# Startup and first convolution pass reworked: layernorm statistics interleaved by row group, router logits packed into one PSUM bank, first-pass combination work shared with GpSimd, and conv matmuls issued chunk by chunk

A Trainium2 kernel in raw Bass for eight cores, reviewed for correctness before it was run.

## The reference

~~~python
import numpy as np
import jax
import jax.numpy as jnp
def _softmax(x, axis=-1):
    return jax.nn.softmax(x, axis=axis)
def _gelu(x):
    return jax.nn.gelu(x, approximate=True)
def _silu(x):
    return jax.nn.silu(x)
def _sigmoid(x):
    return jax.nn.sigmoid(x)
def _layernorm(x, axis=-1, eps=1e-5):
    m = jnp.mean(x, axis=axis, keepdims=True)
    v = jnp.var(x, axis=axis, keepdims=True)
    return (x - m) / jnp.sqrt(v + eps)
def _scatter_add(tgt, idx, src, axis=0):
    return tgt.at[idx].add(src)
def _segment_sum(src, seg, n):
    return jax.ops.segment_sum(src, seg, n)
kernel_name = 'mk_recurrent_d1_jaxref_4096_7d1c74'
def setup_inputs(seed: int = 0):
    np.random.seed(seed)
    _w = jnp.asarray
    def _L0_attn_setup():
        import jax, jax.numpy as jnp
        import numpy as np
        from jax import lax
        BLOCK_LEN = 128
        NEG_INF = -1000000000.0
        key = jax.random.key(seed)
        ks = jax.random.split(key, 8)
        N, L, Dm = (2, 8192, 4096)
        W, H, dh = (1024, 16, 64)
        s = lambda fan: 1.0 / np.sqrt(fan)
        return {'inputs': jax.random.normal(ks[0], (N, L, Dm), jnp.float32), 'conv_w': jax.random.normal(ks[1], (3, Dm, 3 * W), jnp.float32) * s(3 * Dm), 'conv_b': jnp.zeros((3 * W,), jnp.float32), 'wq': jax.random.normal(ks[2], (W, H, dh), jnp.float32) * s(W), 'bq': jnp.zeros((H, dh), jnp.float32), 'wk': jax.random.normal(ks[3], (W, H, dh), jnp.float32) * s(W), 'bk': jnp.zeros((H, dh), jnp.float32), 'wv': jax.random.normal(ks[4], (W, H, dh), jnp.float32) * s(W), 'bv': jnp.zeros((H, dh), jnp.float32), 'wo': jax.random.normal(ks[5], (H, dh, W), jnp.float32) * s(H * dh), 'bo': jnp.zeros((W,), jnp.float32), 'proj_w': jax.random.normal(ks[6], (W, Dm), jnp.float32) * s(W), 'proj_b': jnp.zeros((Dm,), jnp.float32)}
    _L0_attn_in = _L0_attn_setup()
    def _L0_ffn_setup():
        import jax, jax.numpy as jnp
        import numpy as np
        K_TOP = 8
        key = jax.random.key(seed)
        k1, k2, k3 = jax.random.split(key, 3)
        B, S, H, E = (4, 4096, 4096, 64)
        hidden_states = jax.random.normal(k1, (B, S, H), dtype=jnp.float32)
        router_weight = jax.random.normal(k2, (E, H), dtype=jnp.float32)
        router_bias = jnp.zeros((E,), dtype=jnp.float32)
        expert_bias = jax.random.normal(k3, (E, H), dtype=jnp.float32) * 0.1
        return {'hidden_states': hidden_states, 'router_weight': router_weight, 'router_bias': router_bias, 'expert_bias': expert_bias}
    _L0_ffn_in = _L0_ffn_setup()
    _d = {
        "L0_attn_inputs": _L0_attn_in["inputs"],
        "L0_attn_conv_w": _L0_attn_in["conv_w"],
        "L0_attn_conv_b": _L0_attn_in["conv_b"],
        "L0_attn_wq": _L0_attn_in["wq"],
        "L0_attn_bq": _L0_attn_in["bq"],
        "L0_attn_wk": _L0_attn_in["wk"],
        "L0_attn_bk": _L0_attn_in["bk"],
        "L0_attn_wv": _L0_attn_in["wv"],
        "L0_attn_bv": _L0_attn_in["bv"],
        "L0_attn_wo": _L0_attn_in["wo"],
        "L0_attn_bo": _L0_attn_in["bo"],
        "L0_attn_proj_w": _L0_attn_in["proj_w"],
        "L0_attn_proj_b": _L0_attn_in["proj_b"],
        "L0_ffn_router_weight": _L0_ffn_in["router_weight"],
        "L0_ffn_router_bias": _L0_ffn_in["router_bias"],
        "L0_ffn_expert_bias": _L0_ffn_in["expert_bias"],
    }
    _x0 = _d["L0_attn_inputs"]
    _d["L0_attn_inputs"] = jax.random.normal(jax.random.fold_in(jax.random.key(seed), 1), (2, 4096, 4096), dtype=_x0.dtype)
    del _x0
    return _d
def reference(L0_attn_inputs, L0_attn_conv_w, L0_attn_conv_b, L0_attn_wq, L0_attn_bq, L0_attn_wk, L0_attn_bk, L0_attn_wv, L0_attn_bv, L0_attn_wo, L0_attn_bo, L0_attn_proj_w, L0_attn_proj_b, L0_ffn_router_weight, L0_ffn_router_bias, L0_ffn_expert_bias):
    def _L0_attn_ref(inputs, conv_w, conv_b, wq, bq, wk, bk, wv, bv, wo, bo, proj_w, proj_b):
        import jax, jax.numpy as jnp
        import numpy as np
        from jax import lax
        BLOCK_LEN = 128
        NEG_INF = -1000000000.0
        N, L, Dm = inputs.shape
        x = lax.conv_general_dilated(inputs, conv_w, window_strides=(1,), padding='SAME', dimension_numbers=('NWC', 'WIO', 'NWC')) + conv_b
        q, k, v = jnp.split(x, 3, axis=-1)
        W_ = q.shape[-1]
        nb = L // BLOCK_LEN
        q = q.reshape(N * nb, BLOCK_LEN, W_)
        k = k.reshape(N * nb, BLOCK_LEN, W_)
        v = v.reshape(N * nb, BLOCK_LEN, W_)
        dh = wq.shape[-1]
        qh = jnp.einsum('btd,dhe->bthe', q, wq) + bq
        kh = jnp.einsum('btd,dhe->bthe', k, wk) + bk
        vh = jnp.einsum('btd,dhe->bthe', v, wv) + bv
        scale = 1.0 / jnp.sqrt(jnp.asarray(dh, qh.dtype))
        scores = jnp.einsum('bqhe,bkhe->bhqk', qh * scale, kh)
        causal = jnp.tril(jnp.ones((BLOCK_LEN, BLOCK_LEN), bool))
        scores = jnp.where(causal, scores, NEG_INF)
        p = jax.nn.softmax(scores, axis=-1)
        o = jnp.einsum('bhqk,bkhe->bqhe', p, vh)
        o = jnp.einsum('bqhe,hed->bqd', o, wo) + bo
        o = o.reshape(N, L, W_)
        return o @ proj_w + proj_b
    def _L0_ffn_ref(hidden_states, router_weight, router_bias, expert_bias):
        import jax, jax.numpy as jnp
        import numpy as np
        K_TOP = 8
        B, S, H = hidden_states.shape
        E = router_weight.shape[0]
        T = B * S
        flat = hidden_states.reshape(T, H)
        logits = jnp.einsum('th,eh->te', flat, router_weight) + router_bias
        scores = jax.nn.softmax(logits, axis=-1)
        topk_w, topk_idx = jax.lax.top_k(scores, K_TOP)
        w_sum = topk_w.sum(axis=-1, keepdims=True)
        w_dense = jnp.zeros((T, E), dtype=scores.dtype).at[jnp.arange(T)[:, None], topk_idx].add(topk_w)
        bias_mix = jnp.einsum('te,eh->th', w_dense, expert_bias)
        out = flat * w_sum + bias_mix
        return out.reshape(B, S, H)
    x = L0_attn_inputs
    xn = _layernorm(x, axis=-1)
    s = _L0_attn_ref(xn, L0_attn_conv_w, L0_attn_conv_b, L0_attn_wq, L0_attn_bq, L0_attn_wk, L0_attn_bk, L0_attn_wv, L0_attn_bv, L0_attn_wo, L0_attn_bo, L0_attn_proj_w, L0_attn_proj_b)
    g = _silu(_L0_ffn_ref(xn, L0_ffn_router_weight, L0_ffn_router_bias, L0_ffn_expert_bias))
    x = x + s * g
    return x
~~~

## The kernel before

This version passed the check below.

~~~python
import contextlib
import numpy as np
import concourse.bass as bass
import concourse.mybir as mybir
from concourse.bass_utils import run_bass_kernel_spmd
F32 = mybir.dt.float32
BF16 = mybir.dt.bfloat16
AF = mybir.ActivationFunctionType
ALU = mybir.AluOpType
AX = mybir.AxisListType
D = 4096
NCH = 32
EPS = 1e-5
NF = 3
NU = 3
LOOK = 2
UNITS = 8
B_V = 0
B_F = 131072
B_U = B_F + NF * 6144
B_CV = B_U + NU * 4096
CVR = 9
B_KH = B_CV + CVR * 2048
B_TA = B_KH + 16384
B_TB = B_TA + 2048
B_ST = B_TB + 2048
AL_BYTES = B_ST + 4096
class Sem:
    def __init__(self, es, nc, name):
        self.h = es.enter_context(nc.semaphore(name))
        self.n = 0
class Eng:
    def __init__(self, sem):
        self.sem = sem
        self.ops = []
        self.got = {}
    def wait(self, *toks):
        for t in toks:
            if t is None:
                continue
            s, v = t
            if self.got.get(s.h.name, 0) >= v:
                continue
            self.got[s.h.name] = v
            self.ops.append(lambda e, s=s, v=v: e.wait_ge(s.h, v))
    def do(self, f, *toks, tok=False):
        self.wait(*toks)
        if not tok:
            self.ops.append(f)
            return None
        self.sem.n += 1
        self.ops.append(lambda e: f(e).then_inc(self.sem.h, 1))
        return (self.sem, self.sem.n)
    def dma(self, sem, out, in_, *toks):
        self.wait(*toks)
        sem.n += 16
        self.ops.append(lambda e: e.dma_start(out=out, in_=in_).then_inc(sem.h, 16))
        return (sem, sem.n)
    def run(self, e):
        for f in self.ops:
            f(e)
def build_program():
    nc = bass.Bass("TRN2", target_bir_lowering=False)
    def din(name, shape):
        return nc.dram_tensor(name, shape, F32, kind="ExternalInput").ap()
    d_x = din("x", [8, 128, D])
    d_xe = din("xe", [2, D])
    d_cw = din("cw", [24, 8, 128, 1536])
    d_wq = din("wq", [8, 128, 1024])
    d_wk = din("wk", [8, 128, 1024])
    d_wv = din("wv", [1024, 1024])
    d_wo = din("wo", [1024, 1024])
    d_pw = din("pw", [1024, D])
    d_rw = din("rw", [128, 2048])
    d_eb = din("eb", [64, D])
    d_cb = din("cbT", [128, 24])
    d_bq = din("bqT", [128, 8])
    d_bk = din("bkT", [128, 8])
    d_bv = din("bvT", [128, 8])
    d_bo = din("boT", [128, 8])
    d_pb = din("pb", [32, 128])
    d_rb = din("rbT", [64, 1])
    d_i128 = din("i128", [128, 128])
    d_mask4 = din("mask4", [128, 512])
    d_ones = din("ones2", [2, 128])
    d_out = nc.dram_tensor("out", [8, 128, D], F32, kind="ExternalOutput").ap()
    d_qh = nc.dram_tensor("qhs", [128, 8192], BF16, kind="Internal").ap()
    d_pbs = nc.dram_tensor("pbs", [2, 32, 128], BF16, kind="Internal").ap()
    with contextlib.ExitStack() as es:
        def sb(name, shape, dt):
            return es.enter_context(nc.sbuf_tensor(name, shape, dt))
        t_i128 = sb("tI128", [128, 128], BF16)
        t_i128f = sb("tI128f", [128, 128], F32)
        t_mask4 = sb("tMask4", [128, 512], BF16)
        t_ones = sb("tOnes", [66, 128], BF16)
        t_pb = sb("tPb", [32, 128], F32)
        t_pbh = sb("tPbh", [32, 128], BF16)
        t_pbl = sb("tPbl", [32, 128], BF16)
        t_cbT = sb("tCbT", [128, 24], F32)
        t_bqT = sb("tBqT", [128, 8], F32)
        t_bkT = sb("tBkT", [128, 8], F32)
        t_bvT = sb("tBvT", [128, 8], F32)
        t_boT = sb("tBoT", [128, 8], F32)
        t_rbT = sb("tRbT", [64, 1], F32)
        t_mv = sb("tMv", [128, 18], F32)
        t_sd = sb("tSd", [128, 9], F32)
        t_r = sb("tR", [128, 9], F32)
        t_rh = sb("tRh", [128, 9], F32)
        t_nmh = sb("tNmh", [128, 9], F32)
        t_eps = sb("tEps", [128, 1], F32)
        t_wsum = sb("tWsum", [128, 8], F32)
        t_sc = sb("tSc", [128, 8], F32)
        t_scb = sb("tScb", [128, 8], F32)
        t_wmT = sb("tWmT", [64, 1024], BF16)
        t_edge = sb("tEdge", [128, 64], F32)
        t_nm = sb("tNm", [128, 32], F32)
        t_rs = sb("tRs", [128, 32], F32)
        t_rr = sb("tRr", [128, 32], F32)
        AL = sb("AL", [128, AL_BYTES // 2], BF16)
        PS = es.enter_context(nc.psum_tensor("PS", [128, 4096], F32))
        def bfv(off, cols, parts=128):
            return AL[0:parts, off // 2:off // 2 + cols]
        def f32v(off, cols, parts=128):
            return AL[0:parts, off // 2:off // 2 + 2 * cols].bitcast(F32)
        def bank(b, n=1):
            return PS[:, 512 * b:512 * (b + n)]
        xn = f32v(B_V, 8 * D).rearrange("p (j f) -> p j f", j=8)
        vreg = bfv(B_V, 65536).rearrange("p (j c f) -> p j c f", j=8, c=NCH)
        fsl = [f32v(B_F + 6144 * i, 1536).rearrange("p (t f) -> p t f", t=3) for i in range(NF)]
        fq = [f32v(B_F + 6144 * i, 1024) for i in range(NF)]
        usl = [bfv(B_U + 4096 * i, 2048).rearrange("p (v c f) -> p v c f", v=4, c=4) for i in range(NU)]
        uq = [bfv(B_U + 4096 * i, 1024) for i in range(NU)]
        cvr = [bfv(B_CV + 2048 * i, 1024) for i in range(CVR)]
        kh = bfv(B_KH, 8192).rearrange("p (c t) -> p c t", c=8)
        ta = f32v(B_TA, 512)
        tb = f32v(B_TB, 512)
        stm = [f32v(B_ST + 2048 * i, 512) for i in range(2)]
        xe = f32v(B_F, D, 2)
        rwT = f32v(B_CV, 2048).rearrange("p (c e) -> p c e", c=NCH)
        stats = f32v(B_CV + 8192, 9 * 48)
        esb = [f32v(B_KH + 4160 * i, 516) for i in range(2)]
        osb = [f32v(B_KH + 4160 * i + 2080, 516) for i in range(2)]
        lgT = f32v(B_KH, 1024, 64)
        lgt = f32v(B_KH + 4096, 512)
        t8a = f32v(B_KH + 6144, 64)
        nm8 = f32v(B_KH + 6400, 8)
        rs8 = f32v(B_KH + 6432, 8)
        ts8 = f32v(B_KH + 6464, 8)
        def vslice(c0, n):
            return [vreg[:, j, c0:c0 + n, :].rearrange("p c f -> p (c f)") for j in range(8)]
        wvb = vslice(0, 4)
        wob = vslice(4, 4)
        pwb = vslice(8, 16)
        vh = vslice(24, 4)
        qh = vslice(28, 4)
        oT = wvb
        ao = [bfv(B_CV + 2048 * i, 1024) for i in range(8)]
        p32 = [f32v(B_F + 4096 * i, 1024) for i in range(2)]
        pbf = [bfv(B_F + 8192 + 2048 * i, 1024) for i in range(2)]
        pts = [bfv(B_F + 12288 + 2048 * i, 1024) for i in range(2)]
        ebv = bfv(B_U, D, 64)
        pbhl = AL[64:66, B_U // 2:B_U // 2 + D]
        xg = [f32v(B_F + 4096 * i, 1024) for i in range(4)]
        gw = [f32v(B_KH + 4096 * i, 1024) for i in range(4)]
        sem = {}
        def S(name):
            if name not in sem:
                sem[name] = Sem(es, nc, name)
            return sem[name]
        PE, DV, AC, GP, SY = (Eng(S(n)) for n in ("cPE", "cDV", "cAC", "cGP", "cSY"))
        def mm(out, lhsT, rhs, start, stop, *toks, tok=False, skip=False):
            return PE.do(lambda e: e.matmul(out, lhsT, rhs, start=start, stop=stop,
                                            skip_group_check=skip), *toks, tok=tok)
        def tr(out, in_, ident, *toks, tok=False):
            return PE.do(lambda e: e.transpose(out, in_, ident), *toks, tok=tok)
        def tt(eng, out, a, b, op, *toks, tok=True):
            return eng.do(lambda e: e.tensor_tensor(out, a, b, op), *toks, tok=tok)
        def act(out, in_, func, *toks, bias=0.0, scale=1.0, accum=None, tok=True):
            if accum is None:
                return AC.do(lambda e: e.activation(out, in_, func, bias=bias, scale=scale),
                             *toks, tok=tok)
            return AC.do(lambda e: e.activation(out, in_, func, bias=bias, scale=scale,
                                                accum_out=accum), *toks, tok=tok)
        k_xe = SY.dma(S("sXE"), xe, d_xe)
        k_x = [[SY.dma(S(f"sX{j}{h}"), xn[:, j, 2048 * h:2048 * h + 2048],
                       d_x[j][:, 2048 * h:2048 * h + 2048]) for h in range(2)] for j in range(8)]
        for t, d in ((t_i128f, d_i128), (t_cbT, d_cb), (t_bqT, d_bq), (t_bkT, d_bk),
                     (t_bvT, d_bv), (t_boT, d_bo), (t_rbT, d_rb), (t_pb, d_pb)):
            k_c1 = AC.dma(S("sC1"), t[:], d)
        k_c1 = AC.dma(S("sC1"), rwT.rearrange("p c e -> p (c e)"), d_rw)
        k_c1 = (S("sC1"), S("sC1").n)
        for t, d in ((t_i128[:], d_i128), (t_mask4[:], d_mask4), (t_ones[64:66, :], d_ones)):
            GP.dma(S("sC2"), t, d)
        k_c2 = (S("sC2"), S("sC2").n)
        k_eps = DV.do(lambda e: e.memset(t_eps[:], EPS), tok=True)
        def ln_stats(j, src, rows, loads):
            s0 = 48 * j
            k = None
            for c in range(8):
                k = DV.do(lambda e, c=c: e.bn_stats(stats[rows, s0 + 6 * c:s0 + 6 * c + 6],
                                                    src[rows, 512 * c:512 * c + 512]),
                          loads[c * len(loads) // 8], tok=(c == 7))
            k = DV.do(lambda e: e.bn_aggr(t_mv[rows, 2 * j:2 * j + 2], stats[rows, s0:s0 + 48]),
                      k, tok=True)
            k = act(t_sd[rows, j:j + 1], t_mv[rows, 2 * j + 1:2 * j + 2], AF.Sqrt, k, k_eps,
                    bias=t_eps[rows, :])
            k = DV.do(lambda e: e.reciprocal(t_r[rows, j:j + 1], t_sd[rows, j:j + 1]), k, tok=True)
            k = DV.do(lambda e: e.tensor_scalar(t_rh[rows, j:j + 1], t_r[rows, j:j + 1], 0.5, None,
                                                ALU.mult), k, tok=True)
            return DV.do(lambda e: e.tensor_scalar(t_nmh[rows, j:j + 1], t_mv[rows, 2 * j:2 * j + 1],
                                                   t_rh[rows, j:j + 1], -1.0, ALU.mult, ALU.mult),
                         k, tok=True)
        def ln_apply(j, src, rows, k, n):
            w = D // n
            out = []
            for q in range(n):
                sl = src[rows, w * q:w * q + w]
                out.append(act(sl, sl, AF.Identity, k, bias=t_nmh[rows, j:j + 1],
                               scale=t_rh[rows, j:j + 1]))
            return out
        r2 = slice(0, 2)
        k = ln_stats(8, xe, r2, [k_xe])
        k_xen = ln_apply(8, xe, r2, k, 1)[0]
        ed = PS[:, 0:64].rearrange("p (c s) -> p c s", c=NCH)
        for c in range(NCH):
            k_ed = tr(ed[:, c, :], xe[0:2, 128 * c:128 * c + 128], t_i128f[0:2, 0:2],
                      k_xen, k_c1, tok=(c == NCH - 1))
        k = act(t_pbh[:], t_pb[:], AF.Copy, k_c1)
        k = tt(DV, t_pbl[:], t_pb[:], t_pbh[:], ALU.subtract, k)
        SY.dma(S("sPB"), d_pbs[0], t_pbh[:], k)
        k_pbs = SY.dma(S("sPB"), d_pbs[1], t_pbl[:])
        k_edge = act(t_edge[:], PS[:, 0:64], AF.Identity, k_ed)
        all_r = slice(0, 128)
        k_xn = []
        for j in range(8):
            k = ln_stats(j, xn[:, j, :], all_r, k_x[j])
            k_xn.append(ln_apply(j, xn[:, j, :], all_r, k, 4))
        passes = [("conv", p) for p in range(9)] + [("q", 0)] + \
                 [("conv", p) for p in range(9, 17)] + [("k", 0)] + \
                 [("conv", p) for p in range(17, 24)]
        stream = [(kind, p, g) for kind, p in passes for g in range(UNITS)]
        f_free = [[k_ed] for _ in range(NF)]
        u_free = [None] * NU
        s_free = [None, None]
        u_ready = [None] * len(stream)
        def prep(n):
            if n >= len(stream):
                return
            kind, p, g = stream[n]
            f, u = n % NF, n % NU
            if kind == "conv":
                k = SY.dma(S(f"sF{f}"), fsl[f].rearrange("p t f -> p (t f)"), d_cw[p, g], *f_free[f])
                us = usl[u].rearrange("p v c f -> p v (c f)")
                k1 = act(us[:, 0::3, :], fsl[f][:, 0::2, :], AF.Copy, k, u_free[u], scale=2.0)
                st = stm[n % 2]
                k2 = tt(DV, st, fsl[f][:, 0, :], fsl[f][:, 2, :], ALU.add, k)
                tt(DV, us[:, 1, :], st, fsl[f][:, 1, :], ALU.add, k2, u_free[u], tok=False)
                k3 = tt(DV, us[:, 2, :], st, fsl[f][:, 1, :], ALU.subtract)
                f_free[f] = [k1, k3]
                u_ready[n] = [k1, k3]
            else:
                src = d_wq if kind == "q" else d_wk
                k = SY.dma(S(f"sF{f}"), fq[f], src[g], *f_free[f])
                k1 = DV.do(lambda e: e.tensor_copy(uq[u], fq[f]), k, u_free[u], tok=True)
                f_free[f] = [k1]
                u_ready[n] = [k1]
        drip = []
        def dripped(n):
            for _ in range(n):
                if drip:
                    drip.pop(0)()
        p_lg = PS[0:64, 2048:3072]
        bE, bO = bank(6), bank(7)
        k_ecopy = k_ocopy = None
        k_v = [None] * NCH
        k_rt = [None] * NCH
        k_eo = [None] * NCH
        k_pool = [None] * NCH
        eo_free = [[None], [None]]
        k_pass = {}
        rd = {}
        u_next = 0
        def h2(a):
            return a.rearrange("p (h f) -> p h f", h=2)
        def conv_unit(n, setb, v_toks):
            kind, p, g = stream[n]
            u = n % NU
            PE.wait(*u_ready[n])
            k = None
            for cc in range(4):
                c = 4 * g + cc
                PE.wait(v_toks[c])
                for v in (1, 2, 3, 0):
                    k = mm(h2(bank(setb + v)), usl[u][:, v, cc, :],
                           vreg[:, 2 * v:2 * v + 2, c, :],
                           c == 0, c == NCH - 1, tok=(cc == 3 and v == 0))
            u_free[u] = k
            return k
        PE.wait(k_edge)
        for n in range(LOOK):
            prep(n)
        for st_ in range(NCH + 3):
            c = st_
            if c < NCH:
                i = c % 2
                for j in range(4):
                    k = tr(bE[:, 128 * j:128 * j + 128], xn[:, j, 128 * c:128 * c + 128],
                           t_i128f[:], k_xn[j][c // 8], k_ecopy, tok=(j == 3))
                k_te = k
                for j in range(4):
                    k = tr(bO[:, 128 * j:128 * j + 128], xn[:, 4 + j, 128 * c:128 * c + 128],
                           t_i128f[:], k_xn[4 + j][c // 8], k_ocopy, tok=(j == 3))
                k_to = k
                k_ecopy = act(esb[i][:, 0:512], bE, AF.Copy, k_te, *eo_free[i])
                k_ocopy = act(osb[i][:, 1:513], bO, AF.Copy, k_to)
                GP.do(lambda e, i=i, c=c: e.tensor_copy(esb[i][:, 512:513], t_edge[:, 2 * c + 1:2 * c + 2]),
                      k_edge, *eo_free[i])
                k_p = GP.do(lambda e, i=i, c=c: e.tensor_copy(osb[i][:, 0:1], t_edge[:, 2 * c:2 * c + 1]),
                            tok=True)
                E0, E1 = esb[i][:, 0:512], esb[i][:, 1:513]
                O0, O1 = osb[i][:, 0:512], osb[i][:, 1:513]
                def vout(v):
                    return vreg[:, 2 * v:2 * v + 2, c, :]
                tt(DV, vout(1), h2(E0), h2(O1), ALU.add, k_ecopy, k_ocopy, tok=False)
                tt(DV, vout(2), h2(O1), h2(E0), ALU.subtract, tok=False)
                tt(DV, vout(3), h2(E0), h2(E1), ALU.subtract, k_p, tok=False)
                k_v[c] = tt(DV, vout(0), h2(O0), h2(O1), ALU.subtract)
                k_eo[c] = (k_ecopy, k_ocopy)
            c = st_ - 1
            if 0 <= c < NCH:
                i = c % 2
                mm(p_lg[:, 0:512], rwT[:, c, :], esb[i][:, 0:512], c == 0, c == NCH - 1,
                   k_eo[c][0], k_c1)
                k_rt[c] = mm(p_lg[:, 512:1024], rwT[:, c, :], osb[i][:, 1:513], c == 0, c == NCH - 1,
                             k_eo[c][1], tok=True)
                eo_free[i] = [k_v[c], k_rt[c]]
            c = st_ - 2
            if c >= 0 and c % 4 == 3:
                g = c // 4
                prep(g + LOOK)
                k_pass[0] = conv_unit(g, 0, k_v)
        n_done = UNITS
        k_lg = []
        for h in range(2):
            k_lg.append(DV.do(lambda e, h=h: e.tensor_scalar(
                lgT[:, 512 * h:512 * h + 512], p_lg[:, 512 * h:512 * h + 512], 2.0, t_rbT[:],
                ALU.mult, ALU.add), k_rt[NCH - 1], k_v[NCH - 1], tok=True))
        k_lgfree = k_lg[1]
        lgt3 = lgt.rearrange("p (j f) -> p j f", j=8)
        t8a3 = t8a.rearrange("p (j k) -> p j k", j=8)
        def each(f, n, *toks):
            k = None
            for j in range(n):
                k = DV.do(lambda e, j=j: f(e, j), *toks, tok=(j == n - 1))
            return k
        def router_pe1(pb_):
            k = None
            for j in range(8):
                k = tr(pb_[:, 64 * j:64 * j + 64], lgT[:, 128 * j:128 * j + 128],
                       t_i128f[0:64, 0:64], *k_lg, tok=(j == 7))
            rd["k"] = DV.do(lambda e: e.tensor_copy(lgt, pb_), k, tok=True)
            return rd["k"]
        def r_max():
            rd["k"] = DV.do(lambda e: e.reduce_max(nm8, lgt3, axis=AX.X, negate=True), rd["k"], tok=True)
        def r_sub():
            rd["k"] = each(lambda e, j: e.tensor_scalar(lgt3[:, j, :], lgt3[:, j, :],
                                                        nm8[:, j:j + 1], None, ALU.add), 8, rd["k"])
        def r_exp():
            rd["k"] = act(lgt, lgt, AF.Exp, rd["k"])
        def r_top():
            rd["k"] = each(lambda e, j: e.max(t8a3[:, j, :], lgt3[:, j, :]), 8, rd["k"])
        def r_sum():
            DV.do(lambda e: e.reduce_sum(ts8, t8a3, axis=AX.X), rd["k"])
            k = DV.do(lambda e: e.reduce_sum(rs8, lgt3, axis=AX.X), tok=True)
            rd["k"] = DV.do(lambda e: e.reciprocal(rs8, rs8), k, tok=True)
        def r_keep():
            k = tt(DV, t_wsum[:], ts8, rs8, ALU.mult, rd["k"])
            k = tt(DV, t_sc[:], t_wsum[:], t_r[:, 0:8], ALU.mult, k)
            k = tt(DV, t_scb[:], t_sc[:], t_mv[:, 0:16:2], ALU.mult, k)
            rd["sc"] = DV.do(lambda e: e.tensor_scalar(t_scb[:], t_scb[:], -1.0, None, ALU.mult),
                             k, tok=True)
            rd["k"] = each(lambda e, j: e.scalar_tensor_tensor(
                lgt3[:, j, :], lgt3[:, j, :], t8a[:, 8 * j + 7:8 * j + 8], lgt3[:, j, :],
                ALU.is_ge, ALU.mult), 8)
        def r_norm():
            rd["k"] = each(lambda e, j: e.tensor_scalar(lgt3[:, j, :], lgt3[:, j, :],
                                                        rs8[:, j:j + 1], None, ALU.mult), 8, rd["k"])
        def router_pe2(pa, pb_):
            k = None
            for j in range(8):
                dst = (pa, pb_)[j // 4][0:64, 128 * (j % 4):128 * (j % 4) + 128]
                k = tr(dst, lgt3[:, j, :], t_i128f[:], rd["k"], tok=(j % 4 == 3))
                if j % 4 == 3:
                    h = j // 4
                    rd["wm"] = DV.do(lambda e, h=h, b_=(pa, pb_)[h]: e.tensor_copy(
                        t_wmT[:, 512 * h:512 * h + 512], b_[0:64, :]), k, tok=True)
            return rd["wm"]
        cv_tok = {}
        cv_free = [k_rt[NCH - 1]] * CVR
        set_free = [None, None]
        def b8(z):
            return z.rearrange("p (b t) -> p b t", b=8)
        def eo(z, e):
            return z.rearrange("p (b e t) -> p b e t", b=8, e=2)[:, :, e, :]
        def evac_parts(p, setb, si, kp):
            i = p % CVR
            st = {}
            def e0():
                st["a"] = act(ta, bank(setb + 1), AF.Identity, kp, st_prev.get("d"),
                              bias=t_cbT[:, p:p + 1])
            def e1():
                st["b"] = tt(DV, tb, bank(setb + 2), ta, ALU.add, st["a"])
            def e2():
                st["y0"] = tt(DV, eo(cvr[i], 0), b8(bank(setb)), b8(tb), ALU.add, st["b"], cv_free[i])
            def e3():
                st["d1"] = tt(DV, ta, ta, bank(setb + 2), ALU.subtract)
            def e4():
                st["d"] = tt(DV, eo(cvr[i], 1), b8(ta), b8(bank(setb + 3)), ALU.subtract, st["d1"])
                st_prev["d"] = st["d"]
                cv_tok[p] = st["d"]
                set_free[si] = st["d"]
            return [e0, e1, e2, e3, e4]
        st_prev = {}
        def proj_unit(n, setb, si, kind, g, cv0):
            u = n % NU
            pr = setb + 2 * (g % 2)
            PE.wait(*u_ready[n])
            PE.wait(pj_free[g % 2])
            k = None
            for kc in range(8):
                for h in range(2):
                    k = mm(bank(pr + h), uq[u][:, 128 * kc:128 * kc + 128],
                           cvr[(cv0 + kc) % CVR][:, 512 * h:512 * h + 512],
                           kc == 0, kc == 7, cv_tok[cv0 + kc], tok=(kc == 7 and h == 1))
            u_free[u] = k
            bias, sc = (t_bqT, 0.125) if kind == "q" else (t_bkT, 1.0)
            for h in range(2):
                ke = act(kh[:, g, 512 * h:512 * h + 512], bank(pr + h), AF.Identity, k, kh_free[0],
                         k_bq, bias=bias[:, g:g + 1], scale=sc)
            pj_free[g % 2] = ke
            set_free[si] = ke
            for kc in range(8):
                cv_free[(cv0 + kc) % CVR] = k
            return ke
        k_bq = DV.do(lambda e: e.tensor_scalar(t_bqT[:], t_bqT[:], 0.125, None, ALU.mult),
                     k_c1, tok=True)
        kh_free = [None]
        pj_free = [None, None]
        drip.extend(evac_parts(0, 0, 0, k_pass[0]))
        si = 1
        set_free[1] = k_lgfree
        set_free[0] = None
        k_unit23 = []
        for pi, (kind, p) in enumerate(passes[1:], 1):
            setb = 4 * si
            if kind == "conv":
                while drip and set_free[si] is None:
                    drip.pop(0)()
                PE.wait(set_free[si])
                if p == 1:
                    PE.wait(k_ecopy, k_ocopy)
                if p == 2:
                    PE.wait(router_pe1(bank(setb)))
                    drip.extend([r_max, r_sub, r_exp, r_top, r_sum, r_keep, r_norm])
                if p == 5:
                    while drip:
                        drip.pop(0)()
                    PE.wait(router_pe2(bank(setb), bank(setb + 3)))
                for g in range(UNITS):
                    prep(n_done + LOOK)
                    dripped(1)
                    k_pass[p] = conv_unit(n_done, setb, k_v)
                    if p == 23:
                        k_unit23.append(k_pass[p])
                    n_done += 1
                set_free[si] = None
                drip.extend(evac_parts(p, setb, si, k_pass[p]))
            else:
                while drip:
                    drip.pop(0)()
                PE.wait(set_free[si])
                if kind == "q":
                    kh_free[0] = rd["wm"]
                else:
                    kh_free[0] = k_qsp
                pj_free[0] = pj_free[1] = None
                for g in range(UNITS):
                    prep(n_done + LOOK)
                    ke = proj_unit(n_done, setb, si, kind, g, 0 if kind == "q" else 8)
                    n_done += 1
                if kind == "q":
                    k_qsp = SY.dma(S("sQS"), d_qh, kh.rearrange("p c t -> p (c t)"), ke)
                k_kh = ke
            si ^= 1
        while drip:
            drip.pop(0)()
        for kc in range(8):
            k_wv = GP.dma(S("sWV"), wvb[kc], d_wv[128 * kc:128 * kc + 128, :], k_unit23[0])
        for kc in range(8):
            k_wo = GP.dma(S("sWO"), wob[kc], d_wo[128 * kc:128 * kc + 128, :], k_unit23[1])
        for kc in range(8):
            k_pw = GP.dma(S("sPW"), pwb[kc], d_pw[128 * kc:128 * kc + 128, :], k_unit23[5])
        for c in range(8):
            k_qh = SY.dma(S("sQL"), qh[c], d_qh[:, 1024 * c:1024 * c + 1024], k_unit23[7], k_qsp)
        def blk2(a, b):
            return a[:, 128 * b:128 * b + 128]
        setb = 4 * si
        PE.wait(set_free[si], k_wv)
        vfree = [(), ()]
        k_vh = []
        for b in range(8):
            pr = setb + 2 * (b % 2)
            PE.wait(*vfree[b % 2])
            for h in range(2):
                for kc in range(8):
                    k = mm(bank(pr + h), blk2(cvr[(16 + kc) % CVR], b),
                           wvb[kc][:, 512 * h:512 * h + 512], kc == 0, kc == 7,
                           cv_tok[16 + kc], tok=(kc == 7))
                if h == 0:
                    ke0 = act(vh[b][:, 0:512], bank(pr), AF.Copy, k)
                else:
                    ke1 = DV.do(lambda e, b=b, pr=pr: e.tensor_copy(vh[b][:, 512:1024], bank(pr + 1)),
                                k, tok=True)
            vfree[b % 2] = (ke0, ke1)
            k_vh.append((ke0, ke1))
        k_vpe = k
        bS = [[bank(0), bank(1)], [bank(2), bank(3)]]
        bT = bank(4).bitcast(BF16)
        bA = bank(6)
        bW = [bank(5), bank(7)]
        NHB = 16
        a = [dict() for _ in range(NHB)]
        def at_s(n):
            b, h = divmod(n, 2)
            i = n % 2
            if n == 0:
                PE.wait(k_kh, k_qh, k_c2, cv_tok[23], *k_vh[6], *k_vh[7])
            if n >= 2:
                PE.wait(a[n - 2]["exp"])
            for par in range(2):
                mm(bS[i][par], t_i128[:], t_mask4[:], True, False)
            for q in range(4):
                for par in range(2):
                    rows = slice(64 * par, 64 * par + 64)
                    a[n]["s"] = mm(bS[i][par][:, 128 * q:128 * q + 128],
                                   blk2(qh[4 * h + q], b)[rows], blk2(kh[:, 4 * h + q, :], b)[rows],
                                   False, q == 3, tok=(q == 3 and par == 1))
        def at_max(n):
            i = n % 2
            for par in range(2):
                o = 16 * i + 4 * par
                a[n]["max"] = DV.do(lambda e, par=par, o=o: e.reduce_max(
                    t_nm[:, o:o + 4], bS[i][par].rearrange("p (q t) -> p q t", q=4),
                    axis=AX.X, negate=True), a[n]["s"], tok=True)
        def at_exp(n):
            i = n % 2
            if n >= 2:
                AC.wait(a[n - 2]["nrm"])
            for par in range(2):
                for q in range(4):
                    o = 16 * i + 4 * par + q
                    z = 512 * par + 128 * q
                    a[n]["exp"] = act(p32[i][:, z:z + 128], bS[i][par][:, 128 * q:128 * q + 128], AF.Exp,
                                      a[n]["max"], bias=t_nm[:, o:o + 1], accum=t_rs[:, o:o + 1],
                                      tok=(par == 1 and q == 3))
        def at_nrm(n):
            i = n % 2
            o = 16 * i
            k = DV.do(lambda e: e.reciprocal(t_rr[:, o:o + 8], t_rs[:, o:o + 8]), a[n]["exp"], tok=True)
            if n >= 2:
                DV.wait(a[n - 2]["t"])
            a[n]["nrm"] = tt(DV, pbf[i].rearrange("p (q t) -> p q t", q=8),
                             p32[i].rearrange("p (q t) -> p q t", q=8),
                             t_rr[:, o:o + 8].unsqueeze(2).to_broadcast([128, 8, 128]), ALU.mult, k)
        def at_t(n):
            i = n % 2
            PE.wait(a[n]["nrm"])
            if n >= 1:
                PE.wait(a[n - 1]["pts"])
            for z in range(8):
                a[n]["t"] = tr(bT[:, 128 * z:128 * z + 128], pbf[i][:, 128 * z:128 * z + 128],
                               t_i128[:], tok=(z == 7))
        def at_pts(n):
            i = n % 2
            if n >= 2:
                AC.wait(a[n - 2]["pv"])
            a[n]["pts"] = act(pts[i], bT, AF.Copy, a[n]["t"])
        def at_pv(n):
            b, h = divmod(n, 2)
            i = n % 2
            PE.wait(a[n]["pts"])
            if n >= 1:
                PE.wait(a[n - 1]["o"])
            for q in range(4):
                for par in range(2):
                    hd = 2 * (4 * h + q) + par
                    z = 512 * par + 128 * q
                    a[n]["pv"] = mm(bA[64 * par:64 * par + 64, 128 * q:128 * q + 128],
                                    vh[b][:, 64 * hd:64 * hd + 64], pts[i][:, z:z + 128],
                                    True, True, tok=(q == 3 and par == 1), skip=True)
        def at_o(n):
            b, h = divmod(n, 2)
            dst = vreg[:, 4 * h:4 * h + 4, 0:4, :].rearrange("p j c f -> p j (c f)")
            dst = dst[:, :, 128 * b:128 * b + 128]
            bias = t_bvT[:, 4 * h:4 * h + 4].unsqueeze(2).to_broadcast([128, 4, 128])
            a[n]["o"] = tt(DV, dst, bA.rearrange("p (j t) -> p j t", j=4), bias, ALU.add,
                           a[n]["pv"], k_vpe)
        k_ao = {}
        w_free = [None, None]
        def wo_group(j):
            PE.wait(a[4 * j + 3]["o"], k_wo)
            for c in range(8):
                dst = bW[c % 2][:, 0:256]
                PE.wait(w_free[c % 2])
                for kc in range(8):
                    k = mm(dst, wob[kc][:, 128 * c:128 * c + 128],
                           oT[kc][:, 256 * j:256 * j + 256], kc == 0, kc == 7,
                           tok=(kc == 7), skip=True)
                out = ao[c].rearrange("p (e j b t) -> p j b e t", e=2, j=4, b=2)[:, j]
                dst = dst.rearrange("p (b e t) -> p b e t", b=2, e=2)
                if c % 2 == 0:
                    w_free[0] = act(out, dst, AF.Identity, k, k_vpe, bias=t_boT[:, c:c + 1])
                else:
                    w_free[1] = DV.do(lambda e, out=out, dst=dst, c=c: e.tensor_scalar(
                        out, dst, t_boT[:, c:c + 1], None, ALU.add), k, k_vpe, tok=True)
            k_ao[j] = (w_free[0], w_free[1])
        for n in range(NHB + 2):
            if n < NHB:
                at_s(n)
                at_max(n)
                at_exp(n)
            if 0 <= n - 1 < NHB:
                at_nrm(n - 1)
                at_t(n - 1)
                at_pts(n - 1)
            if 0 <= n - 2 < NHB:
                at_pv(n - 2)
                at_o(n - 2)
                if (n - 2) % 4 == 3:
                    wo_group((n - 2) // 4)
        last = a[NHB - 1]
        k_eb = GP.dma(S("sEB"), ebv, d_eb, k_unit23[7])
        for i in range(2):
            k_pb = SY.dma(S("sPB2"), pbhl[i:i + 1, :],
                          d_pbs[i].rearrange("(o a) b -> o (a b)", o=1), k_pbs, k_unit23[7])
        NM = 32
        NX = 4
        def piece(m):
            q, s4 = divmod(m, 4)
            return q // 2 + 4 * (q % 2), 1024 * s4
        x_tok = [None] * NM
        z_tok = [None] * NM
        g_tok = [None] * NM
        s_tok = [None] * NM
        m_tok = [None] * NM
        o_tok = [None] * NM
        w_tok = [None] * NM
        def load(m):
            if m < NM:
                t, s0 = piece(m)
                w = o_tok[m - NX] if m >= NX else last["pv"]
                x_tok[m] = SY.dma(S(f"sXG{m % NX}"), xg[m % NX], d_x[t][:, s0:s0 + 1024], w)
        def finish(m):
            t, s0 = piece(m)
            i = m % 4
            m_tok[m] = tt(DV, gw[i], bank(4 * (m % 2), 2), gw[i], ALU.mult, g_tok[m], s_tok[m])
            o_tok[m] = tt(GP, gw[i], gw[i], xg[i], ALU.add, m_tok[m], x_tok[m])
            load(m + NX)
            w_tok[m] = SY.dma(S(f"sOUT{i}"), d_out[t][:, s0:s0 + 1024], gw[i], o_tok[m])
        for m in range(NX):
            load(m)
        PE.wait(last["exp"], a[NHB - 2]["exp"], last["pts"], last["o"], *k_ao[3], k_eb, k_pb)
        DV.wait(last["s"], rd["sc"])
        for m in range(NM):
            t, s0 = piece(m)
            i = m % 4
            sb0 = 4 * (m % 2)
            if m >= 2:
                PE.wait(z_tok[m - 2], m_tok[m - 2])
            PE.wait(*k_ao[t % 4])
            for h in range(2):
                c0 = s0 + 512 * h
                kg = mm(bank(sb0 + 2 + h), t_wmT[:, 128 * t:128 * t + 128], ebv[:, c0:c0 + 512],
                        True, True, tok=(h == 1))
            for h in range(2):
                c0 = s0 + 512 * h
                for kc in range(8):
                    mm(bank(sb0 + h), ao[kc][:, 128 * t:128 * t + 128], pwb[kc][:, c0:c0 + 512],
                       kc == 0, False, k_pw)
                s_tok[m] = mm(bank(sb0 + h), t_ones[64:66, :], pbhl[:, c0:c0 + 512], False, True,
                              tok=(h == 1))
            z_tok[m] = DV.do(lambda e, i=i, t=t, sb0=sb0: e.scalar_tensor_tensor(
                gw[i], xg[i], t_sc[:, t:t + 1], bank(sb0 + 2, 2), ALU.mult, ALU.add),
                x_tok[m], kg, w_tok[m - 4] if m >= 4 else None, tok=True)
            g_tok[m] = act(gw[i], gw[i], AF.Silu, z_tok[m], bias=t_scb[:, t:t + 1])
            if m >= 1:
                finish(m - 1)
        finish(NM - 1)
        SY.wait(*w_tok[NM - 4:])
        with nc.Block() as blk:
            blk.sync(SY.run)
            blk.gpsimd(GP.run)
            blk.tensor(PE.run)
            blk.vector(DV.run)
            blk.scalar(AC.run)
    return nc
def _prep(inputs):
    f32 = np.float32
    def arr(name):
        return np.asarray(inputs[name], f32)
    def cont(z):
        return np.ascontiguousarray(z)
    x = arr("L0_attn_inputs").reshape(8192, D)
    cw = cont(arr("L0_attn_conv_w").reshape(3, 8, 4, 128, 24, 128).transpose(4, 1, 3, 0, 2, 5)
              .reshape(24, 8, 128, 1536))
    def heads(name):
        return cont(arr(name).reshape(8, 128, 8, 128).transpose(2, 1, 0, 3).reshape(8, 128, 1024))
    pos = np.concatenate([2 * np.arange(64), 2 * np.arange(64) + 1])
    m1 = np.where(pos[None, :] <= pos[:, None], f32(0.0), f32(-1e9)).astype(f32)
    common = dict(
        cw=cw, wq=heads("L0_attn_wq"), wk=heads("L0_attn_wk"),
        wv=cont(arr("L0_attn_wv").reshape(1024, 1024)),
        wo=cont(arr("L0_attn_wo").reshape(1024, 1024)),
        pw=cont(arr("L0_attn_proj_w")),
        rw=cont(arr("L0_ffn_router_weight").reshape(64, 32, 128).transpose(2, 1, 0).reshape(128, 2048)),
        eb=cont(arr("L0_ffn_expert_bias")),
        cbT=cont(arr("L0_attn_conv_b").reshape(24, 128).T),
        bqT=cont(arr("L0_attn_bq").reshape(8, 128).T),
        bkT=cont(arr("L0_attn_bk").reshape(8, 128).T),
        bvT=cont(arr("L0_attn_bv").reshape(8, 128).T),
        boT=cont(arr("L0_attn_bo").reshape(8, 128).T),
        pb=cont(arr("L0_attn_proj_b").reshape(32, 128)),
        rbT=cont(arr("L0_ffn_router_bias").reshape(64, 1)),
        i128=np.eye(128, dtype=f32),
        mask4=cont(np.concatenate([m1] * 4, axis=1)),
        ones2=np.ones((2, 128), f32),
    )
    zrow = np.zeros((1, D), f32)
    maps = []
    for c in range(8):
        lo = c * 1024
        xs = x[lo:lo + 1024]
        left = zrow if lo % 4096 == 0 else x[lo - 1:lo]
        right = zrow if (lo + 1024) % 4096 == 0 else x[lo + 1024:lo + 1025]
        m = dict(common)
        m["x"] = cont(np.concatenate([xs[0::2], xs[1::2]], 0).reshape(8, 128, D))
        m["xe"] = cont(np.concatenate([left, right], 0))
        maps.append(m)
    return maps
def kernel(**inputs):
    maps = _prep(inputs)
    nc = build_program()
    res = run_bass_kernel_spmd(nc, maps, core_ids=list(range(8)))
    out = np.empty((8, 1024, D), np.float32)
    for c, r in enumerate(res.results):
        y = np.asarray(r["out"]).reshape(1024, D)
        out[c, 0::2] = y[:512]
        out[c, 1::2] = y[512:]
    return out.reshape(2, 4096, D)
~~~

## The change

The change shortens the opening phase, before the convolution passes reach steady state. Loads and layernorm work alternate between even and odd row groups. The half reciprocal deviation comes directly from `Sqrt(4*var + 4*eps)`, and each group's coefficients are computed between the next group's statistics. The router's even and odd logits share one bank on separate partition halves. One of the four Winograd-style input combinations moves to GpSimd, and pass 0's matmuls issue one chunk per step instead of four at a time.

~~~diff
--- before.py
+++ after.py
@@ -78,9 +78,9 @@
     d_bk = din("bkT", [128, 8])
     d_bv = din("bvT", [128, 8])
     d_bo = din("boT", [128, 8])
     d_pb = din("pb", [32, 128])
-    d_rb = din("rbT", [64, 1])
+    d_rb = din("rbT", [128, 1])
     d_i128 = din("i128", [128, 128])
     d_mask4 = din("mask4", [128, 512])
     d_ones = din("ones2", [2, 128])
     d_out = nc.dram_tensor("out", [8, 128, D], F32, kind="ExternalOutput").ap()
@@ -100,12 +100,11 @@
         t_bqT = sb("tBqT", [128, 8], F32)
         t_bkT = sb("tBkT", [128, 8], F32)
         t_bvT = sb("tBvT", [128, 8], F32)
         t_boT = sb("tBoT", [128, 8], F32)
-        t_rbT = sb("tRbT", [64, 1], F32)
+        t_rbT = sb("tRbT", [128, 1], F32)
         t_mv = sb("tMv", [128, 18], F32)
         t_sd = sb("tSd", [128, 9], F32)
-        t_r = sb("tR", [128, 9], F32)
         t_rh = sb("tRh", [128, 9], F32)
         t_nmh = sb("tNmh", [128, 9], F32)
         t_eps = sb("tEps", [128, 1], F32)
         t_wsum = sb("tWsum", [128, 8], F32)
@@ -139,9 +138,9 @@
         rwT = f32v(B_CV, 2048).rearrange("p (c e) -> p c e", c=NCH)
         stats = f32v(B_CV + 8192, 9 * 48)
         esb = [f32v(B_KH + 4160 * i, 516) for i in range(2)]
         osb = [f32v(B_KH + 4160 * i + 2080, 516) for i in range(2)]
-        lgT = f32v(B_KH, 1024, 64)
+        lgT = f32v(B_KH, 512)
         lgt = f32v(B_KH + 4096, 512)
         t8a = f32v(B_KH + 6144, 64)
         nm8 = f32v(B_KH + 6400, 8)
         rs8 = f32v(B_KH + 6432, 8)
@@ -182,32 +181,37 @@
             return AC.do(lambda e: e.activation(out, in_, func, bias=bias, scale=scale,
                                                 accum_out=accum), *toks, tok=tok)
         k_xe = SY.dma(S("sXE"), xe, d_xe)
         k_x = [[SY.dma(S(f"sX{j}{h}"), xn[:, j, 2048 * h:2048 * h + 2048],
-                       d_x[j][:, 2048 * h:2048 * h + 2048]) for h in range(2)] for j in range(8)]
-        for t, d in ((t_i128f, d_i128), (t_cbT, d_cb), (t_bqT, d_bq), (t_bkT, d_bk),
+                       d_x[j][:, 2048 * h:2048 * h + 2048]) for h in range(2)]
+               for j in (0, 4, 1, 5, 2, 6, 3, 7)]
+        k_x = [k_x[i] for i in (0, 2, 4, 6, 1, 3, 5, 7)]
+        k_i128f = AC.dma(S("sC0"), t_i128f[:], d_i128)
+        for t, d in ((t_cbT, d_cb), (t_bqT, d_bq), (t_bkT, d_bk),
                      (t_bvT, d_bv), (t_boT, d_bo), (t_rbT, d_rb), (t_pb, d_pb)):
-            k_c1 = AC.dma(S("sC1"), t[:], d)
-        k_c1 = AC.dma(S("sC1"), rwT.rearrange("p c e -> p (c e)"), d_rw)
+            AC.dma(S("sC1"), t[:], d)
+        AC.dma(S("sC1"), rwT.rearrange("p c e -> p (c e)"), d_rw)
         k_c1 = (S("sC1"), S("sC1").n)
         for t, d in ((t_i128[:], d_i128), (t_mask4[:], d_mask4), (t_ones[64:66, :], d_ones)):
             GP.dma(S("sC2"), t, d)
         k_c2 = (S("sC2"), S("sC2").n)
-        k_eps = DV.do(lambda e: e.memset(t_eps[:], EPS), tok=True)
-        def ln_stats(j, src, rows, loads):
+        k_eps = DV.do(lambda e: e.memset(t_eps[:], 4.0 * EPS), tok=True)
+        def ln_stats(j, src, rows, loads, c0, c1):
             s0 = 48 * j
             k = None
-            for c in range(8):
+            for c in range(c0, c1):
                 k = DV.do(lambda e, c=c: e.bn_stats(stats[rows, s0 + 6 * c:s0 + 6 * c + 6],
                                                     src[rows, 512 * c:512 * c + 512]),
                           loads[c * len(loads) // 8], tok=(c == 7))
+            return k
+        def ln_var(j, rows, k):
+            s0 = 48 * j
             k = DV.do(lambda e: e.bn_aggr(t_mv[rows, 2 * j:2 * j + 2], stats[rows, s0:s0 + 48]),
                       k, tok=True)
-            k = act(t_sd[rows, j:j + 1], t_mv[rows, 2 * j + 1:2 * j + 2], AF.Sqrt, k, k_eps,
-                    bias=t_eps[rows, :])
-            k = DV.do(lambda e: e.reciprocal(t_r[rows, j:j + 1], t_sd[rows, j:j + 1]), k, tok=True)
-            k = DV.do(lambda e: e.tensor_scalar(t_rh[rows, j:j + 1], t_r[rows, j:j + 1], 0.5, None,
-                                                ALU.mult), k, tok=True)
+            return act(t_sd[rows, j:j + 1], t_mv[rows, 2 * j + 1:2 * j + 2], AF.Sqrt, k, k_eps,
+                       bias=t_eps[rows, :], scale=4.0)
+        def ln_coef(j, rows, k):
+            k = DV.do(lambda e: e.reciprocal(t_rh[rows, j:j + 1], t_sd[rows, j:j + 1]), k, tok=True)
             return DV.do(lambda e: e.tensor_scalar(t_nmh[rows, j:j + 1], t_mv[rows, 2 * j:2 * j + 1],
                                                    t_rh[rows, j:j + 1], -1.0, ALU.mult, ALU.mult),
                          k, tok=True)
         def ln_apply(j, src, rows, k, n):
@@ -218,24 +222,27 @@
                 out.append(act(sl, sl, AF.Identity, k, bias=t_nmh[rows, j:j + 1],
                                scale=t_rh[rows, j:j + 1]))
             return out
         r2 = slice(0, 2)
-        k = ln_stats(8, xe, r2, [k_xe])
-        k_xen = ln_apply(8, xe, r2, k, 1)[0]
+        k = ln_var(8, r2, ln_stats(8, xe, r2, [k_xe], 0, 8))
+        k_xen = ln_apply(8, xe, r2, ln_coef(8, r2, k), 1)[0]
         ed = PS[:, 0:64].rearrange("p (c s) -> p c s", c=NCH)
         for c in range(NCH):
             k_ed = tr(ed[:, c, :], xe[0:2, 128 * c:128 * c + 128], t_i128f[0:2, 0:2],
-                      k_xen, k_c1, tok=(c == NCH - 1))
-        k = act(t_pbh[:], t_pb[:], AF.Copy, k_c1)
-        k = tt(DV, t_pbl[:], t_pb[:], t_pbh[:], ALU.subtract, k)
-        SY.dma(S("sPB"), d_pbs[0], t_pbh[:], k)
-        k_pbs = SY.dma(S("sPB"), d_pbs[1], t_pbl[:])
-        k_edge = act(t_edge[:], PS[:, 0:64], AF.Identity, k_ed)
+                      k_xen, k_i128f, tok=(c == NCH - 1))
         all_r = slice(0, 128)
-        k_xn = []
-        for j in range(8):
-            k = ln_stats(j, xn[:, j, :], all_r, k_x[j])
-            k_xn.append(ln_apply(j, xn[:, j, :], all_r, k, 4))
+        k_xn = [None] * 8
+        k_sd = None
+        for i in range(8):
+            j = (i % 2) * 4 + i // 2
+            ln_stats(j, xn[:, j, :], all_r, k_x[j], 0, 2)
+            if i:
+                jp = ((i - 1) % 2) * 4 + (i - 1) // 2
+                k_xn[jp] = ln_apply(jp, xn[:, jp, :], all_r, ln_coef(jp, all_r, k_sd), 4)
+            k_sd = ln_var(j, all_r, ln_stats(j, xn[:, j, :], all_r, k_x[j], 2, 8))
+            if i == 1:
+                k_edge = act(t_edge[:], PS[:, 0:64], AF.Identity, k_ed)
+        k_xn[7] = ln_apply(7, xn[:, 7, :], all_r, ln_coef(7, all_r, k_sd), 4)
         passes = [("conv", p) for p in range(9)] + [("q", 0)] + \
                  [("conv", p) for p in range(9, 17)] + [("k", 0)] + \
                  [("conv", p) for p in range(17, 24)]
         stream = [(kind, p, g) for kind, p in passes for g in range(UNITS)]
@@ -268,9 +275,9 @@
         def dripped(n):
             for _ in range(n):
                 if drip:
                     drip.pop(0)()
-        p_lg = PS[0:64, 2048:3072]
+        p_lg = bank(4)
         bE, bO = bank(6), bank(7)
         k_ecopy = k_ocopy = None
         k_v = [None] * NCH
         k_rt = [None] * NCH
@@ -281,21 +288,22 @@
         rd = {}
         u_next = 0
         def h2(a):
             return a.rearrange("p (h f) -> p h f", h=2)
-        def conv_unit(n, setb, v_toks):
+        def conv_unit(n, setb, v_toks, ccs=range(4)):
             kind, p, g = stream[n]
             u = n % NU
             PE.wait(*u_ready[n])
             k = None
-            for cc in range(4):
+            for cc in ccs:
                 c = 4 * g + cc
-                PE.wait(v_toks[c])
+                PE.wait(*v_toks[c])
                 for v in (1, 2, 3, 0):
                     k = mm(h2(bank(setb + v)), usl[u][:, v, cc, :],
                            vreg[:, 2 * v:2 * v + 2, c, :],
                            c == 0, c == NCH - 1, tok=(cc == 3 and v == 0))
-            u_free[u] = k
+            if 3 in ccs:
+                u_free[u] = k
             return k
         PE.wait(k_edge)
         for n in range(LOOK):
             prep(n)
@@ -322,31 +330,31 @@
                 def vout(v):
                     return vreg[:, 2 * v:2 * v + 2, c, :]
                 tt(DV, vout(1), h2(E0), h2(O1), ALU.add, k_ecopy, k_ocopy, tok=False)
                 tt(DV, vout(2), h2(O1), h2(E0), ALU.subtract, tok=False)
-                tt(DV, vout(3), h2(E0), h2(E1), ALU.subtract, k_p, tok=False)
-                k_v[c] = tt(DV, vout(0), h2(O0), h2(O1), ALU.subtract)
+                k_v0 = tt(GP, vout(0), h2(O0), h2(O1), ALU.subtract, k_ecopy, k_ocopy)
+                k_v[c] = (tt(DV, vout(3), h2(E0), h2(E1), ALU.subtract, k_p), k_v0)
                 k_eo[c] = (k_ecopy, k_ocopy)
             c = st_ - 1
             if 0 <= c < NCH:
                 i = c % 2
-                mm(p_lg[:, 0:512], rwT[:, c, :], esb[i][:, 0:512], c == 0, c == NCH - 1,
-                   k_eo[c][0], k_c1)
-                k_rt[c] = mm(p_lg[:, 512:1024], rwT[:, c, :], osb[i][:, 1:513], c == 0, c == NCH - 1,
-                             k_eo[c][1], tok=True)
-                eo_free[i] = [k_v[c], k_rt[c]]
-            c = st_ - 2
-            if c >= 0 and c % 4 == 3:
-                g = c // 4
-                prep(g + LOOK)
-                k_pass[0] = conv_unit(g, 0, k_v)
+                mm(p_lg[0:64, :], rwT[:, c, :], esb[i][:, 0:512], c == 0, c == NCH - 1,
+                   k_eo[c][0], k_c1, skip=True)
+                k_rt[c] = mm(p_lg[64:128, :], rwT[:, c, :], osb[i][:, 1:513], c == 0, c == NCH - 1,
+                             k_eo[c][1], tok=True, skip=True)
+                eo_free[i] = [*k_v[c], k_rt[c]]
+            c = st_ - 3
+            if c >= 0:
+                if c % 4 == 0:
+                    prep(c // 4 + LOOK)
+                k_pass[0] = conv_unit(c // 4, 0, k_v, [c % 4])
         n_done = UNITS
-        k_lg = []
-        for h in range(2):
-            k_lg.append(DV.do(lambda e, h=h: e.tensor_scalar(
-                lgT[:, 512 * h:512 * h + 512], p_lg[:, 512 * h:512 * h + 512], 2.0, t_rbT[:],
-                ALU.mult, ALU.add), k_rt[NCH - 1], k_v[NCH - 1], tok=True))
-        k_lgfree = k_lg[1]
+        k = act(t_pbh[:], t_pb[:], AF.Copy, k_c1)
+        k = tt(DV, t_pbl[:], t_pb[:], t_pbh[:], ALU.subtract, k)
+        SY.dma(S("sPB"), d_pbs[0], t_pbh[:], k)
+        k_pbs = SY.dma(S("sPB"), d_pbs[1], t_pbl[:])
+        k_lgfree = DV.do(lambda e: e.tensor_scalar(lgT, p_lg, 2.0, t_rbT[:], ALU.mult, ALU.add),
+                         k_rt[NCH - 1], *k_v[NCH - 1], tok=True)
         lgt3 = lgt.rearrange("p (j f) -> p j f", j=8)
         t8a3 = t8a.rearrange("p (j k) -> p j k", j=8)
         def each(f, n, *toks):
             k = None
@@ -354,12 +362,14 @@
                 k = DV.do(lambda e, j=j: f(e, j), *toks, tok=(j == n - 1))
             return k
         def router_pe1(pb_):
             k = None
-            for j in range(8):
-                k = tr(pb_[:, 64 * j:64 * j + 64], lgT[:, 128 * j:128 * j + 128],
-                       t_i128f[0:64, 0:64], *k_lg, tok=(j == 7))
-            rd["k"] = DV.do(lambda e: e.tensor_copy(lgt, pb_), k, tok=True)
+            for j in range(4):
+                k = tr(pb_[:, 128 * j:128 * j + 128], lgT[:, 128 * j:128 * j + 128],
+                       t_i128f[:], k_lgfree, tok=(j == 3))
+            rd["k"] = DV.do(lambda e: e.tensor_copy(
+                lgt.rearrange("p (e j f) -> p j e f", e=2, j=4),
+                pb_.rearrange("p (j e f) -> p j e f", e=2, j=4)), k, tok=True)
             return rd["k"]
         def r_max():
             rd["k"] = DV.do(lambda e: e.reduce_max(nm8, lgt3, axis=AX.X, negate=True), rd["k"], tok=True)
         def r_sub():
@@ -374,9 +384,10 @@
             k = DV.do(lambda e: e.reduce_sum(rs8, lgt3, axis=AX.X), tok=True)
             rd["k"] = DV.do(lambda e: e.reciprocal(rs8, rs8), k, tok=True)
         def r_keep():
             k = tt(DV, t_wsum[:], ts8, rs8, ALU.mult, rd["k"])
-            k = tt(DV, t_sc[:], t_wsum[:], t_r[:, 0:8], ALU.mult, k)
+            k = DV.do(lambda e: e.scalar_tensor_tensor(t_sc[:], t_wsum[:], 2.0, t_rh[:, 0:8],
+                                                       ALU.mult, ALU.mult), k, tok=True)
             k = tt(DV, t_scb[:], t_sc[:], t_mv[:, 0:16:2], ALU.mult, k)
             rd["sc"] = DV.do(lambda e: e.tensor_scalar(t_scb[:], t_scb[:], -1.0, None, ALU.mult),
                              k, tok=True)
             rd["k"] = each(lambda e, j: e.scalar_tensor_tensor(
@@ -729,9 +740,9 @@
         bkT=cont(arr("L0_attn_bk").reshape(8, 128).T),
         bvT=cont(arr("L0_attn_bv").reshape(8, 128).T),
         boT=cont(arr("L0_attn_bo").reshape(8, 128).T),
         pb=cont(arr("L0_attn_proj_b").reshape(32, 128)),
-        rbT=cont(arr("L0_ffn_router_bias").reshape(64, 1)),
+        rbT=cont(np.tile(arr("L0_ffn_router_bias").reshape(64, 1), (2, 1))),
         i128=np.eye(128, dtype=f32),
         mask4=cont(np.concatenate([m1] * 4, axis=1)),
         ones2=np.ones((2, 128), f32),
     )
~~~

## The check

The check is the build for the chip, then a run in the instruction-level simulator with its race detector on. The run must end, and the outputs must be finite and agree with the reference within bounds. The ways it can end:

A. it passes
B. a data race: two accesses to the same memory (SBUF, PSUM or DRAM) that nothing orders, a PSUM bank conflict among them
C. a semaphore race: a wait that different increments can meet, or an increment or clear that is not ordered with a wait and can change what the wait sees
D. deadlock or hang: instructions wait on each other for ever, whether the build finds the cycle, the simulator stops, or the run times out
E. NaN or inf turns up in an output or on the way
F. wrong values: finite, but they differ from the reference by more than the check allows
G. a read of memory that was never written or still holds another tile's data, or an access out of bounds
H. the build refuses the kernel: no space, an operand or instruction that the hardware rules do not allow, or a check of the builder such as low-precision accumulation
I. the chip stops the program with an error

## The review, before the run

**GpSimd combination (least trusted).** On each trip GpSimd runs `e.tensor_copy(osb[i][:, 0:1], ...)`, whose token is `k_p`. It then runs `k_v0 = tt(GP, vout(0), h2(O0), h2(O1), ALU.subtract, k_ecopy, k_ocopy)`.
- `O0` is `osb[i][:, 0:512]`, so the subtract reads column 0, which the copy has just written.
- Its waits cover only `cAC`. Neither ACT token follows from this trip's `k_p`, because ACT waits on `eo_free[i]` from two trips earlier.
- In the old code DVE did this subtract after waiting on `k_p`. That wait now guards only `vout(3)`, on DVE.
- Program order on GpSimd is all that is left, on all 32 trips. The rest of the kernel puts a token on same-engine read-after-write: `k2` in `prep`, `st["b"]` and `st["d1"]` in the evacuation, and the chain in `r_keep`.
- The Trainium skill (GPSIMD Engine Reference) says an instruction's completion gates semaphore waiters and does not hold back the next Pool instruction. The measured stale read there is between different cores. Here writer and reader cover the same 128 partitions, so each core reads its own bytes. Silicon may therefore be right, but a detector that needs a semaphore edge sees an unordered write and read.

**Other hazards of that move.**
- `vout(0)` overwrites `xn` groups 0 and 1 of chunk c. PE's transposes finish before `k_ecopy` and `k_ocopy`, so this is safe.
- Reuse of `esb`/`osb` waits on `eo_free[i] = [*k_v[c], k_rt[c]]`, which includes the GpSimd token. Safe.
- PE waits on both producers through `PE.wait(*v_toks[c])`. Safe.
- All operands are in SBUF, as GpSimd requires.

**Router bank.** `p_lg[0:64]` and `p_lg[64:128]` are interleaved accumulation groups in bank 4. The Trainium skill (PSUM — Partial Sum Buffer) makes `first_mm` clearing per bank and written quadrant. Quadrants 0–1 and 2–3 are therefore independent, and neither start erases the other group's bits. Output at partition 64 with M=64 already occurs in `at_pv`, although in bf16. DVE reads the bank after `k_rt[31]`; pass 1 reuses it after `k_lgfree`. Bank 5 is no longer used here.

**Logit layout.** A transposed block has columns `(e f)`. The copy maps `(j e f)` to slot `4*e + j`, which is the old order of even groups 0–3 and odd groups 4–7. The bias is tiled to 128 rows. `lgT` now covers 2048 bytes over `esb[0]` and is written after every reader has finished.

**Chunked conv.**
- `c = st_ - 3` runs 0 to 31 over the 35 steps.
- `prep(g+2)` at c=4g reuses the slot of unit g-1, whose token was set at c=4g-1.
- `u_free` is set only when `3 in ccs`, and the final `k_pass[0]` is the token of chunk 31.
- Units 2 to 9 are prepared here and the later loop resumes at 10. No deadlock found.

**Layernorm.**
- `k_x` is put back in order correctly by indices (0,2,4,6,1,3,5,7).
- The `jp` sequence is 0,4,1,5,2,6,3, and group 7 follows the loop.
- `bn_aggr` waits for the c==7 token. Each in-place apply follows its coefficients, hence all statistics reads.
- 1/sqrt(4v+4eps) is exactly half the old reciprocal, and `t_sc` multiplies it by 2.

**Constants.** `sC1` now carries eight DMAs and the wait is for 128. `sC0` guards the identity before the first PE use. `t_rbT` reaches DVE after `k_c1` through ACT's `t_pbh` copy and through PE. The `t_pbl` spill comes later, but `k_pbs` still guards its reload.

**Space.** SBUF use shrinks slightly.

A: 0.35, B: 0.53, C: 0.01, D: 0.02, E: 0.01, F: 0.04, G: 0.01, H: 0.02, I: 0.01

Forecast: B

## The result

The version failed with a data race.

~~~text
RaceCondition: Single-core race (core 0)
READ(AL) without proper synchronization with prior op WRITE(AL) which is Pool instruction #9, but this READ is only synchronized with Pool instructions through #4.
Prior Instruction I-787 :  PL TensorCopy out=[dt.float32@AL_set+45576:[[51200, 128], [1, 1]]] in=[dt.float32@tEdge_set:[[64, 128], [1, 1]]]  update:S[cGP]++1
Current Instruction I-790 :  PL TensorTensor out=[dt.bfloat16@AL_set:[[102400, 128], [8192, 2], [1, 256]]] in=[dt.float32@AL_set+45576:[[51200, 128], [1, 512]], dt.float32@AL_set+45577:[[51200, 128], [1, 512]]] op=AluOpType.subtract  update:S[cGP]++1
~~~

## The repair

A later version passed the same check. Against the failing version:

~~~diff
--- before.py
+++ after.py
@@ -331,7 +331,7 @@
                     return vreg[:, 2 * v:2 * v + 2, c, :]
                 tt(DV, vout(1), h2(E0), h2(O1), ALU.add, k_ecopy, k_ocopy, tok=False)
                 tt(DV, vout(2), h2(O1), h2(E0), ALU.subtract, tok=False)
-                k_v0 = tt(GP, vout(0), h2(O0), h2(O1), ALU.subtract, k_ecopy, k_ocopy)
+                k_v0 = tt(GP, vout(0), h2(O0), h2(O1), ALU.subtract, k_ecopy, k_ocopy, k_p)
                 k_v[c] = (tt(DV, vout(3), h2(E0), h2(E1), ALU.subtract, k_p), k_v0)
                 k_eo[c] = (k_ecopy, k_ocopy)
             c = st_ - 1
~~~

## Why

The faulty line is `k_v0 = tt(GP, vout(0), h2(O0), h2(O1), ALU.subtract, k_ecopy, k_ocopy)`. It reads `O0`, which is `osb[i][:, 0:512]`. Column 0 of that slice is written a few lines earlier on the same engine by `k_p = GP.do(lambda e, i=i, c=c: e.tensor_copy(osb[i][:, 0:1], ...`. Columns 1 to 512 come from ACT, and `k_ocopy` covers them. No wait covers column 0.

The addresses in the message match these two lines.
- `B_KH` is 180224, so `osb[0]` starts at byte 182304, which is fp32 element 45576. The TensorCopy writes one element per partition at `AL_set+45576`.
- The TensorTensor reads 512 elements from 45576 (`O0`) and 512 from 45577 (`O1`). Only the first read contains the copied element.
- The output is `AL_set` with no offset and a step of 8192. `vreg[:, 0:2, c, :]` starts at bf16 element 256·c, so this is trip c = 0, and i = 0 agrees with `osb[0]`.

On that trip GpSimd issues the two edge copies. It then waits on `k_ecopy` and `k_ocopy`, and then subtracts. Both waits are on `cAC`. Two wait instructions would fit the gap between I-787 and I-790.

Neither ACT instruction waited on this trip's `k_p`, so reaching those values says nothing about the copy. The copy does raise a semaphore (`update:S[cGP]++1`), but GpSimd does not wait for it before the subtract. Its next wait on `cGP` comes two trips later, through `eo_free[i]`. The checker therefore reports that the read is synchronised only with earlier Pool instructions.

Before the change the subtract ran on DVE, straight after `tt(DV, vout(3), h2(E0), h2(E1), ALU.subtract, k_p, tok=False)`. That wait on `k_p` held the DVE stream, so it covered `vout(0)` as well. The change moved the subtract to another engine and left the wait behind. The `k_p` in the new `k_v[c]` line holds DVE only.

The repair changes one line and adds `k_p` to the subtract's waits. From the code, `cGP` rises twice per trip, once for `k_p` and once for `k_v0`. The wait on trip c is therefore for 2c+1. The increment it needs comes from an earlier GpSimd instruction that does not depend on the subtract, so no cycle arises. `Eng.wait` does not drop the wait, because the value grows on every trip. The wait orders the read after the copy has completed, so it removes the hazard and does not merely hide it from the checker.

The repair contains no other line, and the repaired version passed. The shared router bank, the split layernorm, the chunked `conv_unit` and the reordered loads therefore needed no change for this check.

The evidence does not settle what `#9` and `#4` count. It does not show the other 31 trips being reported either. They run the same code, but the message covers the first only.

## On a chip

Harm on a chip is not settled. The Trainium skill's GPSIMD Engine Reference says completion does not hold back the next Pool instruction and reports stale reads where a different core wrote the partitions. Here each core would read back its own 16 partitions, and nothing shown measures that case. If the read were stale, column 0 of `vout(0)`, which takes in the left neighbour of the core's first row, could be wrong.

## The review in hindsight

The review chose B and named this exact pair of instructions as the place to trust least. The deciding step was to list what the subtract waits on, then ask whether any of it implies the copy: "Neither ACT token follows from this trip's `k_p`". It also saw where the ordering had been lost: "That wait now guards only `vout(3)`, on DVE."

It kept the question of silicon apart from that of the checker. It saw that writer and reader use the same partitions and still concluded that a detector needing a semaphore edge would object, which is what happened. The other areas it closed, such as the router bank and the chunked matmuls, stayed unchanged in the version that passed. No real flaw shows.

## What to carry to other kernels

When an instruction moves to another engine, list every operand range it reads and find a wait on the new engine for each writer. A wait that stood on a neighbouring instruction of the old engine does not move with it. The new engine's own earlier writes count too: in this check, program order on GpSimd did not order a read after a write, and a wait on the engine's own semaphore did.
